# A change to a kernel

A Trainium2 kernel in raw Bass. Each change is traced through the code before it is run; then its result is given, and at the end why.

## The inputs

From the reference program:

~~~python
kernel_name = 'mk_adaln_ffn_d1_seqx_r2_3c370b'
_drawn_inputs = setup_inputs
def setup_inputs(seed: int=0):
    np.random.seed(seed)
    _w = jnp.asarray
    def _rec_inputs():
        import jax
        import jax.numpy as jnp
        _rk = jax.random.key(seed)
        x = -0.0003929 + 0.9999 * jax.random.normal(jax.random.fold_in(_rk, 1), (128, 128, 512), jnp.float32)
        _lenS = 128 - jax.random.randint(jax.random.fold_in(_rk, 7), (128,), 0, max(1, 128 // 4) + 1, jnp.int32)
        _lenS2 = 128 - jax.random.randint(jax.random.fold_in(_rk, 8), (128,), 0, max(1, 128 // 4) + 1, jnp.int32)
        itok_B_0_63 = jax.random.randint(jax.random.fold_in(_rk, 11), (128,), 0, 64, jnp.int32)
        return (x, itok_B_0_63)
    x, itok_B_0_63 = _rec_inputs()
    def _L0_cond_setup():
        import jax, jax.numpy as jnp
        import numpy as np
        NUM_CATEGORIES = 64
        INPUT_DIM = 512
        HIDDEN_DIM = 512
        B = 128
        S = 64
        key = jax.random.key(seed)
        kx, kc, kw = jax.random.split(key, 3)
        x = jax.random.normal(kx, (B, S, INPUT_DIM), dtype=jnp.float32)
        cat_ids = jax.random.randint(kc, (B,), 0, NUM_CATEGORIES, dtype=jnp.int32)
        W = 0.02 * jax.random.normal(kw, (NUM_CATEGORIES, INPUT_DIM, HIDDEN_DIM), dtype=jnp.float32)
        b = jnp.zeros((NUM_CATEGORIES, HIDDEN_DIM), dtype=jnp.float32)
        return {'x': x, 'cat_ids': cat_ids, 'W': W, 'b': b}
    _L0_cond_all = _L0_cond_setup()
    _L0_cond_in = {k: v for k, v in _L0_cond_all.items() if k in ('W', 'b')}
    del _L0_cond_all
    def _L0_ffn_setup():
        import jax, jax.numpy as jnp
        import numpy as np
        EPS = 1e-08
        key = jax.random.key(seed)
        kx, kw = jax.random.split(key)
        x = jax.random.normal(kx, (8, 2048, 512), dtype=jnp.float32)
        weight = jax.random.normal(kw, (512, 512), dtype=jnp.float32) * (1.0 / np.sqrt(512))
        return {'x': x, 'weight': weight}
    _L0_ffn_all = _L0_ffn_setup()
    _L0_ffn_in = {k: v for k, v in _L0_ffn_all.items() if k in ('weight',)}
    del _L0_ffn_all
    return {'x': x, 'itok_B_0_63': itok_B_0_63, 'L0_cond_W': _L0_cond_in['W'], 'L0_cond_b': _L0_cond_in['b'], 'L0_ffn_weight': _L0_ffn_in['weight']}
def setup_inputs(seed=0):
    import zlib
    import numpy as np
    out = dict(_drawn_inputs(seed))
    spreads = {'L0_cond_b': (0.0, 0.1)}
    factors = {}
    for name, (base, spread) in spreads.items():
        noise = np.random.default_rng([zlib.crc32(name.encode()), seed]).standard_normal(out[name].shape)
        drawn = base * np.exp(spread * noise) if base else spread * noise
        out[name] = jnp.asarray(drawn.astype(out[name].dtype))
    for name, factor in factors.items():
        out[name] = (out[name] * factor).astype(out[name].dtype)
    return out
~~~

## The kernel

This version passes the check below.

~~~python
import concourse.bass as bass
from concourse import mybir
from contextlib import ExitStack
F32 = mybir.dt.float32
F32R = mybir.dt.float32r
BF16 = mybir.dt.bfloat16
I32 = mybir.dt.int32
I16 = mybir.dt.int16
ALU = mybir.AluOpType
ACT = mybir.ActivationFunctionType
AX = mybir.AxisListType
P = 128
EPS = 1e-8
LEVELS = 127.0
HALF_OFFSET = 2.0**14
ROUNDER = 1.5 * 2.0**23 + HALF_OFFSET
NEW, W_OFFSET, BIAS_OFFSET, CATEGORY, COLUMNS = 0, 1, 2, 3, 4
def adaln_ffn(nc, xx, itok, cond_w, cond_b, ffn_t, out):
    B, S, D = out.shape
    C, _, W_FREE = cond_w.shape
    H = cond_b.shape[1]
    O = ffn_t.shape[1] // (H // P)
    KD, KH = D // P, H // P
    assert B == P and S == P and O == D and W_FREE == KD * H
    U = 8
    W_RING, BIAS_RING, XT_RING, Q_RING, STAT_RING = 4, 8, 4, 4, 4
    COND_BANKS, PS_RING = 4, 2
    LO_AHEAD, HI_AHEAD, W_AHEAD, XX_AHEAD = 3, 4, 6, 4
    X_AHEAD, SEED_AHEAD, Y_BEHIND, STORE_BEHIND = 2, 2, 2, 3
    PIECES = 2
    PIECE = W_FREE // PIECES
    BUSY = 12
    ctx = ExitStack()
    with ctx:
        def sb(name, shape, dt=F32):
            return ctx.enter_context(nc.sbuf_tensor("sb_" + name, shape, dt))
        def sem(name):
            return ctx.enter_context(nc.semaphore(name))
        w_raw = sb("w_raw", [P, W_RING * W_FREE])
        w_hi = sb("w_hi", [P, W_RING * W_FREE], F32R)
        w_lo = sb("w_lo", [P, W_RING * W_FREE], F32R)
        bias = sb("bias", [P, BIAS_RING * H])
        x_both = sb("x_both", [P, U, 2 * D])
        xT_hi = sb("xT_hi", [P, XT_RING, D], F32R)
        xT_lo = sb("xT_lo", [P, XT_RING, D], F32R)
        a_rounded = sb("a_rounded", [P, Q_RING, H])
        aT = sb("aT", [P, Q_RING, H], BF16)
        absmax = sb("absmax", [P, STAT_RING])
        a_step = sb("a_step", [P, STAT_RING])
        a_inv = sb("a_inv", [P, STAT_RING])
        y_scale = sb("y_scale", [P, STAT_RING])
        ident = sb("ident", [P, P])
        ident_bf = sb("ident_bf", [P, P], BF16)
        ones = sb("ones", [P, P])
        zeros = sb("zeros", [P, H], BF16)
        rounder = sb("rounder", [P, 1])
        free_index = sb("free_index", [P, P])
        part_index = sb("part_index", [P, 1])
        cat_row_i = sb("cat_row_i", [P, B], I32)
        cat_col_i = sb("cat_col_i", [P, 1], I32)
        cat_row = sb("cat_row", [P, B])
        cat_col = sb("cat_col", [P, 1])
        key_row = sb("key_row", [P, B])
        key_col = sb("key_col", [P, 1])
        key_below = sb("key_below", [P, B])
        cat_below = sb("cat_below", [P, B])
        first_ids = sb("first_ids", [1, 3], I32)
        n_below = sb("n_below", [P, 1])
        rank = sb("rank", [P, 1])
        is_first = sb("is_first", [P, 1], BF16)
        later_cat = sb("later_cat", [P, B], BF16)
        place = sb("place", [P, B], BF16)
        cat_col_bf = sb("cat_col_bf", [P, 1], BF16)
        part_index_bf = sb("part_index_bf", [P, 1], BF16)
        n_cats_below = sb("n_cats_below", [P, 1], I32)
        slots = sb("slots", [P, 2], I32)
        w_offset_col = sb("w_offset_col", [P, 1], BF16)
        bias_offset_col = sb("bias_offset_col", [P, 1], BF16)
        table = sb("table", [1, B, COLUMNS], I32)
        element_table = sb("element_table", [1, B], I32)
        ffn_raw = sb("ffn_raw", [P, KH * O])
        ffn_abs = sb("ffn_abs", [P, KH * O], BF16)
        ffn_sum = sb("ffn_sum", [P, 1])
        w_scale = sb("w_scale", [P, 1])
        w_step = sb("w_step", [P, 1])
        half_up = sb("half_up", [P, 1])
        half_down = sb("half_down", [P, 1])
        ffn_minus = sb("ffn_minus", [P, KH * O], BF16)
        ffnT = sb("ffnT", [P, KH, O], BF16)
        marks = sb("marks", [P, 1])
        def ps(name, dt=F32, n=512):
            return ctx.enter_context(nc.psum_tensor("ps_" + name, [P, n], dt))
        cond_ps = [ps(f"cond{n}") for n in range(COND_BANKS)]
        y_ps = [ps(f"y{n}") for n in range(PS_RING)]
        aT_ps = [ps(f"aT{n}", BF16, 1024) for n in range(PS_RING)]
        cat_row_loaded = sem("cat_row_loaded")
        cat_col_loaded = sem("cat_col_loaded")
        ffn_loaded = sem("ffn_loaded")
        xT0_loaded = sem("xT0_loaded")
        w0_loaded = [sem(f"w0_loaded{k}") for k in range(KD)]
        bias0_loaded = sem("bias0_loaded")
        x_loaded = [sem(f"x_loaded{n}") for n in range(U)]
        w_loaded = [sem(f"w_loaded{n}") for n in range(U)]
        stored = [sem(f"stored{n}") for n in range(U)]
        consts_done = sem("consts_done")
        start_dve = sem("start_dve")
        first_there = sem("first_there")
        placed = sem("placed")
        offsets_there = sem("offsets_there")
        ffn_summed = sem("ffn_summed")
        ffn_sum_mm_done = sem("ffn_sum_mm_done")
        ffn_scaled = sem("ffn_scaled")
        ffn_minus_done = sem("ffn_minus_done")
        ffn_ternary = sem("ffn_ternary")
        table_done = sem("table_done")
        elements_done = sem("elements_done")
        counts_mm_done = sem("counts_mm_done")
        elements_mm_done = sem("elements_mm_done")
        table_mm_done = sem("table_mm_done")
        banks_opened = sem("banks_opened")
        w0_hi_done = sem("w0_hi_done")
        w0_lo_done = sem("w0_lo_done")
        x_taken = sem("x_taken")
        absmax_taken = sem("absmax_taken")
        x_hi_done = sem("x_hi_done")
        x_lo_done = sem("x_lo_done")
        w_hi_done = sem("w_hi_done")
        w_lo_done = sem("w_lo_done")
        bias_seeded = sem("bias_seeded")
        cond_mm_done = sem("cond_mm_done")
        absmax_done = sem("absmax_done")
        a_step_done = sem("a_step_done")
        a_inv_done = sem("a_inv_done")
        y_scale_done = sem("y_scale_done")
        a_rounded_done = sem("a_rounded_done")
        aT_done = sem("aT_done")
        aT_moved = sem("aT_moved")
        y_mm_done = sem("y_mm_done")
        y_done = sem("y_done")
        block = ctx.enter_context(nc.Block())
        def row_of(eng, step, first, n):
            _, values = nc.values_load_multi_w_load_instructions(
                table[0:1, bass.ds(step, 1), first:first + n].rearrange("a s c -> a (s c)"),
                engines=[eng.engine], skip_runtime_bounds_check_because=
                "the table's entries are clamped or ranks among 128 when it is computed")
            return values
        def bounded(eng, value, most):
            return nc.s_assert_within(value, 0, most, skip_runtime_bounds_check_because=
                                      "the table's entries are clamped categories, ranks and slots")
        def element_of(eng, step):
            _, (element,) = nc.values_load_multi_w_load_instructions(
                element_table[0:1, bass.ds(step, 1)], engines=[eng.engine],
                skip_runtime_bounds_check_because="the elements of the table are ranks among 128")
            return bounded(eng, element, B - 1)
        def w_slot(eng, step):
            new, offset = row_of(eng, step, NEW, 2)
            return bounded(eng, new, 1), bounded(eng, offset, (W_RING - 1) * W_FREE)
        def over_steps(eng, body):
            for u in range(U):
                body(0, u, True, False)
            with eng.Fori(1, B // U - 1) as group:
                r0 = eng.snap(group * U)
                for u in range(U):
                    body(r0, u, False, False)
            for u in range(U):
                body(B - U, u, False, True)
        def x_landed(step, n):
            return (step - n) * (16 // U) + 16
        def w_landed(step, n):
            return (step - n) * (32 // U) + (0 if n == 0 else 32)
        @block.sync
        def _(sp):
            sp.dma_start(cat_row_i[:, :], itok.rearrange("(a b) -> a b", a=1).to_broadcast([P, B])).then_inc(cat_row_loaded, 16)
            sp.dma_start(cat_col_i[:, :], itok.rearrange("(p a) -> p a", a=1)).then_inc(cat_col_loaded, 16)
            sp.dma_start(ffn_raw[:, :], ffn_t[:, :]).then_inc(ffn_loaded, 16)
            def store(step, n):
                element = element_of(sp, step)
                sp.wait_ge(y_done, step + 1)
                sp.dma_start(out[bass.ds(element, 1), :, :].rearrange("a s o -> (a s) o"),
                             x_both[:, n, 0:O]).then_inc(stored[n], 16)
            def load_x(element, n):
                sp.dma_start(x_both[:, n, :],
                             xx[bass.ds(element, 1), :, :].rearrange("a s d -> (a s) d")).then_inc(x_loaded[n], 16)
            def load_w(step, n, freed):
                new, w_offset, bias_offset, category = row_of(sp, step, NEW, 4)
                new = bounded(sp, new, 1)
                w_offset = bounded(sp, w_offset, (W_RING - 1) * W_FREE)
                bias_offset = bounded(sp, bias_offset, (BIAS_RING - 1) * H)
                category = bounded(sp, category, C - 1)
                with sp.If(new > 0):
                    if freed is not None:
                        sp.wait_ge(w_lo_done, freed)
                    sp.dma_start(w_raw[:, bass.ds(w_offset, W_FREE)],
                                 cond_w[bass.ds(category, 1), :, :].rearrange("c p f -> (c p) f"),
                                 ).then_inc(w_loaded[n], 16)
                    sp.dma_start(bias[:, bass.ds(bias_offset, H)],
                                 cond_b[bass.ds(category, 1), :].to_broadcast([P, H])).then_inc(w_loaded[n], 16)
                with sp.Else():
                    sp.sem_inc(w_loaded[n], 32)
            sp.wait_ge(first_there, 1)
            _, (category, _, element) = nc.values_load_multi_w_load_instructions(
                first_ids[0:1, 0:3], engines=[sp.engine], skip_runtime_bounds_check_because=
                "a clamped category, and an element among 128")
            element = bounded(sp, element, B - 1)
            category = bounded(sp, category, C - 1)
            sp.dma_start(x_both[:, 0, D:2 * D],
                         xx[bass.ds(element, 1), :, D:2 * D].rearrange("a s d -> (a s) d")).then_inc(xT0_loaded, 16)
            for k in range(KD):
                sp.dma_start(w_raw[:, k * H:(k + 1) * H],
                             cond_w[bass.ds(category, 1), :, k * H:(k + 1) * H].rearrange("c p f -> (c p) f"),
                             ).then_inc(w0_loaded[k], 16)
                if k == 0:
                    sp.dma_start(bias[:, 0:H], cond_b[bass.ds(category, 1), :].to_broadcast([P, H])
                                 ).then_inc(bias0_loaded, 16)
            sp.dma_start(x_both[:, 0, 0:D],
                         xx[bass.ds(element, 1), :, 0:D].rearrange("a s d -> (a s) d")).then_inc(x_loaded[0], 16)
            sp.wait_ge(elements_done, 1)
            load_x(element_of(sp, 1), 1)
            sp.wait_ge(table_done, 1)
            for step in range(1, W_RING):
                load_w(step, step, None)
                if step + 1 < XX_AHEAD:
                    load_x(element_of(sp, step + 1), step + 1)
            for step in range(W_RING, W_AHEAD):
                if step == W_RING:
                    sp.wait_ge(w0_lo_done, KD)
                load_w(step, step, None if step == W_RING else PIECES * (step - W_RING))
            def body(r0, u, first, last):
                r = r0 + u
                if not first or u >= STORE_BEHIND:
                    store(r - STORE_BEHIND, (u - STORE_BEHIND) % U)
                if not last or u + XX_AHEAD < U:
                    n = (u + XX_AHEAD) % U
                    element = element_of(sp, r + XX_AHEAD)
                    if not first or u + XX_AHEAD >= U:
                        sp.wait_ge(stored[n], (r + XX_AHEAD - U - n) * (16 // U) + 16)
                    load_x(element, n)
                if not last or u + W_AHEAD < U:
                    load_w(r + W_AHEAD, (u + W_AHEAD) % U, (r + W_AHEAD - W_RING) * PIECES)
            over_steps(sp, body)
            for u in range(U - STORE_BEHIND, U):
                store(B - U + u, u)
            for n in range(U):
                sp.wait_ge(stored[n], 16 * (B // U))
        @block.gpsimd
        def _(pool):
            pool.memset(ident[:, :], 1.0).then_inc(consts_done, 1)
            pool.memset(ones[:, :], 1.0).then_inc(consts_done, 1)
            pool.memset(rounder[:, :], ROUNDER).then_inc(consts_done, 1)
            pool.iota(free_index[:, :], [[1, P]], base=0, channel_multiplier=0,
                      allow_small_or_imprecise_dtypes=True).then_inc(consts_done, 1)
            pool.iota(part_index[:, :], [[1, 1]], base=0, channel_multiplier=1,
                      allow_small_or_imprecise_dtypes=True).then_inc(consts_done, 1)
            pool.memset(zeros[:, :], 0.0).then_inc(consts_done, 1)
            pool.wait_ge(consts_done, 6)
            pool.affine_select(out=ident[:, :], in_=ident[:, :], compare_op=ALU.is_equal, fill=0.0,
                               base=0, pattern=[[-1, P]], channel_multiplier=1).then_inc(consts_done, 1)
            def split_x(step, n):
                if n == 0 and type(step) is int and step == 0:
                    pool.wait_ge(xT0_loaded, 16)
                else:
                    pool.wait_ge(x_loaded[n], x_landed(step, n))
                    pool.sem_inc(x_taken, 1)
                m = n % XT_RING
                pool.tensor_copy(xT_hi[:, m, :], x_both[:, n, D:2 * D]).then_inc(x_hi_done, 1)
                pool.wait_ge(x_hi_done, step + 1)
                pool.tensor_tensor(xT_lo[:, m, :], x_both[:, n, D:2 * D], xT_hi[:, m, :].bitcast(F32),
                                   ALU.subtract).then_inc(x_lo_done, 1)
            for step in range(X_AHEAD):
                split_x(step, step)
            def body(r0, u, first, last):
                r = r0 + u
                if not last or u + X_AHEAD < U:
                    if not first or u + X_AHEAD >= XT_RING:
                        pool.wait_ge(cond_mm_done, r + X_AHEAD - XT_RING + 1)
                    split_x(r + X_AHEAD, (u + X_AHEAD) % U)
                s = u % STAT_RING
                if first and u == 0:
                    pool.wait_ge(ffn_scaled, 1)
                pool.wait_ge(absmax_done, r + 1)
                pool.sem_inc(absmax_taken, 1)
                pool.tensor_scalar(y_scale[:, s:s + 1], absmax[:, s:s + 1], EPS, w_step[:, 0:1],
                                   ALU.add, ALU.mult).then_inc(y_scale_done, 1)
            over_steps(pool, body)
        @block.scalar
        def _(act):
            def bias_slot(step):
                (bias_offset,) = row_of(act, step, BIAS_OFFSET, 1)
                return bounded(act, bias_offset, (BIAS_RING - 1) * H)
            def seed(bias_offset, n):
                act.activation(cond_ps[n % COND_BANKS][:, :], bias[:, bass.ds(bias_offset, H)],
                               ACT.Copy).then_inc(bias_seeded, 1)
            def split_high(new, offset, step, n):
                with act.If(new > 0):
                    act.wait_ge(w_loaded[n], w_landed(step, n))
                    for piece in range(PIECES):
                        at = offset + piece * PIECE
                        act.activation(w_hi[:, bass.ds(at, PIECE)], w_raw[:, bass.ds(at, PIECE)],
                                       ACT.Copy).then_inc(w_hi_done, 1)
                with act.Else():
                    if type(step) is not int or step > 1:
                        act.wait_ge(w_hi_done, (step - 1) * PIECES)
                    act.sem_inc(w_hi_done, PIECES)
            act.wait_ge(consts_done, 3)
            act.activation(marks[:, 0:1], rounder[:, :], ACT.Abs)
            act.wait_ge(elements_mm_done, 1)
            act.activation(element_table[:, :], y_ps[1][0:1, 0:B], ACT.Copy).then_inc(elements_done, 1)
            act.wait_ge(ffn_loaded, 16)
            act.activation(ffn_abs[:, :], ffn_raw[:, :], ACT.Abs,
                           accum_out=ffn_sum[:, 0:1]).then_inc(ffn_summed, 1)
            for k in range(KD):
                act.wait_ge(w0_loaded[k], 16)
                act.activation(w_hi[:, k * H:(k + 1) * H], w_raw[:, k * H:(k + 1) * H],
                               ACT.Copy).then_inc(w0_hi_done, 1)
                if k == 0:
                    act.wait_ge(banks_opened, COND_BANKS)
                    act.wait_ge(bias0_loaded, 16)
                    seed(0, 0)
            act.wait_ge(table_done, 1)
            for step in range(1, HI_AHEAD):
                new, offset = w_slot(act, step)
                if step < SEED_AHEAD:
                    bias_offset = bias_slot(step)
                split_high(new, offset, step, step)
                if step < SEED_AHEAD:
                    act.wait_ge(w_loaded[step], 32)
                    seed(bias_offset, step)
            def move(step, n, first):
                act.wait_ge(aT_done, step + 1)
                if not first or n >= Q_RING:
                    act.wait_ge(y_mm_done, step - Q_RING + 1)
                act.activation(aT[:, n % Q_RING, :], aT_ps[n % PS_RING][:, 0:H].bitcast(I16), ACT.Copy,
                               bias=-HALF_OFFSET).then_inc(aT_moved, 1)
            def body(r0, u, first, last):
                r = r0 + u
                if not first or u:
                    move(r - 1, (u - 1) % U, first)
                if not first or u >= Q_RING:
                    act.wait_ge(aT_done, r - Q_RING + 1)
                act.wait_ge(a_inv_done, r + 1)
                act.activation(a_rounded[:, u % Q_RING, :], cond_ps[u % COND_BANKS][:, :], ACT.Identity,
                               bias=rounder[:, 0:1], scale=a_inv[:, u % STAT_RING:u % STAT_RING + 1]).then_inc(a_rounded_done, 1)
                if last and u == U - 1:
                    move(r, u, False)
                if not last or u + SEED_AHEAD < U:
                    bias_offset = bias_slot(r + SEED_AHEAD)
                    n = (u + SEED_AHEAD) % U
                    act.wait_ge(w_loaded[n], w_landed(r + SEED_AHEAD, n))
                    seed(bias_offset, n)
                if not last or u + HI_AHEAD < U:
                    new, offset = w_slot(act, r + HI_AHEAD)
                    split_high(new, offset, r + HI_AHEAD, (u + HI_AHEAD) % U)
            over_steps(act, body)
        @block.vector
        def _(dve):
            begun = [0]
            def begin(instruction):
                begun[0] += 1
                instruction.then_inc(start_dve, 1)
            def done():
                dve.wait_ge(start_dve, begun[0])
            dve.wait_ge(cat_row_loaded, 16)
            begin(dve.tensor_scalar(cat_row[:, :], cat_row_i[:, :], 0.0, float(C - 1), ALU.max, ALU.min))
            dve.wait_ge(consts_done, 7)
            done()
            begin(dve.scalar_tensor_tensor(key_row[:, :], cat_row[:, :], float(B), free_index[:, :], ALU.mult, ALU.add))
            begin(dve.tensor_reduce(first_ids[0:1, 0:1], cat_row[0:1, :], AX.X, ALU.min))
            done()
            begin(dve.tensor_reduce(first_ids[0:1, 1:2], key_row[0:1, :], AX.X, ALU.min))
            done()
            dve.tensor_scalar(first_ids[0:1, 2:3], first_ids[0:1, 1:2], B - 1, None, ALU.bitwise_and).then_inc(first_there, 1)
            dve.wait_ge(cat_col_loaded, 16)
            begin(dve.tensor_scalar(cat_col[:, :], cat_col_i[:, :], 0.0, float(C - 1), ALU.max, ALU.min))
            done()
            begin(dve.scalar_tensor_tensor(key_col[:, :], cat_col[:, :], float(B), part_index[:, :], ALU.mult, ALU.add))
            begin(dve.tensor_scalar(cat_below[:, :], cat_row[:, :], cat_col[:, 0:1], None, ALU.is_lt))
            begin(dve.tensor_scalar(later_cat[:, :], cat_row[:, :], cat_col[:, 0:1], None, ALU.is_gt))
            done()
            begin(dve.tensor_copy(cat_col_bf[:, :], cat_col[:, :]))
            begin(dve.tensor_copy(part_index_bf[:, :], part_index[:, :]))
            begin(dve.tensor_scalar(key_below[:, :], key_row[:, :], key_col[:, 0:1], None, ALU.is_lt))
            begin(dve.tensor_reduce(n_below[:, :], cat_below[:, :], AX.X, ALU.add))
            done()
            begin(dve.tensor_reduce(rank[:, :], key_below[:, :], AX.X, ALU.add))
            done()
            begin(dve.tensor_tensor(is_first[:, :], rank[:, :], n_below[:, :], ALU.is_equal))
            begin(dve.tensor_scalar(place[:, :], free_index[:, :], rank[:, 0:1], None, ALU.is_equal))
            done()
            dve.sem_inc(placed, 1)
            dve.wait_ge(counts_mm_done, 1)
            begin(dve.tensor_copy(n_cats_below[:, :], y_ps[0][:, 0:1]))
            done()
            begin(dve.tensor_scalar(slots[:, 0:1], n_cats_below[:, :], W_RING - 1, None, ALU.bitwise_and))
            begin(dve.tensor_scalar(slots[:, 1:2], n_cats_below[:, :], BIAS_RING - 1, None, ALU.bitwise_and))
            done()
            begin(dve.tensor_scalar(w_offset_col[:, :], slots[:, 0:1], float(W_FREE), None, ALU.mult))
            begin(dve.tensor_scalar(bias_offset_col[:, :], slots[:, 1:2], float(H), None, ALU.mult))
            begin(dve.tensor_copy(ident_bf[:, :], ident[:, :]))
            done()
            dve.sem_inc(offsets_there, 1)
            dve.wait_ge(table_mm_done, 1)
            dve.tensor_copy(table[:, :, :].rearrange("a b c -> a (b c)"), cond_ps[COND_BANKS - 1][0:1, :]).then_inc(table_done, 1)
            for k in range(KD):
                dve.wait_ge(w0_hi_done, k + 1)
                dve.tensor_tensor(w_lo[:, k * H:(k + 1) * H], w_raw[:, k * H:(k + 1) * H],
                                  w_hi[:, k * H:(k + 1) * H].bitcast(F32), ALU.subtract).then_inc(w0_lo_done, 1)
            def split_low(new, offset, step):
                with dve.If(new > 0):
                    for piece in range(PIECES):
                        at = offset + piece * PIECE
                        dve.wait_ge(w_hi_done, (step - 1) * PIECES + piece + 1)
                        dve.tensor_tensor(w_lo[:, bass.ds(at, PIECE)], w_raw[:, bass.ds(at, PIECE)],
                                          w_hi[:, bass.ds(at, PIECE)].bitcast(F32), ALU.subtract).then_inc(w_lo_done, 1)
                with dve.Else():
                    if type(step) is not int or step > 1:
                        dve.wait_ge(w_lo_done, (step - 1) * PIECES)
                    dve.sem_inc(w_lo_done, PIECES)
            dve.wait_ge(table_done, 1)
            for step in range(1, LO_AHEAD):
                new, offset = w_slot(dve, step)
                split_low(new, offset, step)
            def ternary_begin():
                dve.wait_ge(ffn_sum_mm_done, 1)
                begin(dve.tensor_scalar(w_scale[:, :], y_ps[0][:, 8:9], 1.0 / (O * H), EPS, ALU.mult, ALU.add))
                done()
                begin(dve.tensor_scalar(half_up[:, :], w_scale[:, :], 0.5, None, ALU.mult))
                begin(dve.tensor_scalar(half_down[:, :], w_scale[:, :], -0.5, None, ALU.mult))
                dve.tensor_scalar(w_step[:, :], w_scale[:, :], 1.0 / LEVELS, None, ALU.mult).then_inc(ffn_scaled, 1)
                done()
                dve.tensor_scalar(ffn_minus[:, :], ffn_raw[:, :], half_down[:, 0:1], None,
                                  ALU.is_lt).then_inc(ffn_minus_done, 1)
            def ternary_end():
                dve.wait_ge(ffn_minus_done, 1)
                dve.scalar_tensor_tensor(ffnT[:, :, :].rearrange("p k o -> p (k o)"), ffn_raw[:, :], half_up[:, 0:1],
                                         ffn_minus[:, :], ALU.is_gt, ALU.subtract).then_inc(ffn_ternary, 1)
            def result(step, n):
                s = n % STAT_RING
                dve.wait_ge(y_mm_done, step + 1)
                dve.wait_ge(y_scale_done, step + 1)
                dve.scalar_tensor_tensor(x_both[:, n, 0:O], y_ps[n % PS_RING][:, :], y_scale[:, s:s + 1],
                                         x_both[:, n, 0:D], ALU.mult, ALU.add).then_inc(y_done, 1)
            def body(r0, u, first, last):
                r = r0 + u
                s = u % STAT_RING
                dve.wait_ge(cond_mm_done, r + 1)
                dve.tensor_reduce(absmax[:, s:s + 1], cond_ps[u % COND_BANKS][:, :], AX.X, ALU.max,
                                  apply_absolute_value=True).then_inc(absmax_done, 1)
                dve.wait_ge(absmax_done, r + 1)
                dve.tensor_scalar(a_step[:, s:s + 1], absmax[:, s:s + 1], EPS, 1.0 / LEVELS,
                                  ALU.add, ALU.mult).then_inc(a_step_done, 1)
                dve.wait_ge(a_step_done, r + 1)
                dve.reciprocal(a_inv[:, s:s + 1], a_step[:, s:s + 1]).then_inc(a_inv_done, 1)
                if first and u == 0:
                    ternary_begin()
                elif first and u == 1:
                    ternary_end()
                else:
                    if first and u == Y_BEHIND:
                        dve.wait_ge(x_loaded[0], 16)
                    result(r - Y_BEHIND, (u - Y_BEHIND) % U)
                if not last or u + LO_AHEAD < U:
                    new, offset = w_slot(dve, r + LO_AHEAD)
                    split_low(new, offset, r + LO_AHEAD)
            over_steps(dve, body)
            for u in range(U - Y_BEHIND, U):
                result(B - U + u, u)
        @block.tensor
        def _(pe):
            def open_bank(n):
                pe.matmul(cond_ps[n][:, :], zeros[:, 0:P], zeros[:, :], start=True, stop=True,
                          skip_group_check=True).then_inc(banks_opened, 1)
            pe.wait_ge(consts_done, 6)
            for n in range(COND_BANKS - 1):
                open_bank(n)
            pe.wait_ge(placed, 1)
            pe.matmul(y_ps[0][:, 0:1], later_cat[:, :], is_first[:, :], start=True, stop=True).then_inc(counts_mm_done, 1)
            pe.matmul(y_ps[1][0:1, 0:B], part_index_bf[:, 0:1], place[:, :], start=True, stop=True).then_inc(elements_mm_done, 1)
            table_ps = cond_ps[COND_BANKS - 1][0:1, :].rearrange("a (b c) -> a b c", c=COLUMNS)
            pe.matmul(table_ps[:, :, NEW], is_first[:, 0:1], place[:, :], start=True, stop=False, skip_group_check=True)
            pe.matmul(table_ps[:, :, CATEGORY], cat_col_bf[:, 0:1], place[:, :], start=False, stop=False, skip_group_check=True)
            pe.wait_ge(offsets_there, 1)
            pe.matmul(table_ps[:, :, W_OFFSET], w_offset_col[:, 0:1], place[:, :], start=False, stop=False, skip_group_check=True)
            pe.matmul(table_ps[:, :, BIAS_OFFSET], bias_offset_col[:, 0:1], place[:, :], start=False, stop=True,
                      skip_group_check=True).then_inc(table_mm_done, 1)
            def keep_busy(n):
                for _ in range(n):
                    pe.matmul(y_ps[1][:, :], zeros[:, 0:P], zeros[:, :], start=True, stop=True)
            pe.wait_ge(elements_done, 1)
            keep_busy(BUSY // 2)
            pe.wait_ge(table_done, 1)
            open_bank(COND_BANKS - 1)
            pe.wait_ge(ffn_summed, 1)
            pe.matmul(y_ps[0][:, 8:9], ones[:, :], ffn_sum[:, :], start=True, stop=True).then_inc(ffn_sum_mm_done, 1)
            keep_busy(BUSY - BUSY // 2)
            def second_product(step, n, first):
                pe.wait_ge(aT_moved, step + 1)
                if first and n == 0:
                    pe.wait_ge(ffn_ternary, 1)
                if not first or n >= PS_RING:
                    pe.wait_ge(y_done, step - PS_RING + 1)
                for k in range(KH):
                    last_mm = pe.matmul(y_ps[n % PS_RING][:, :], aT[:, n % Q_RING, k * P:(k + 1) * P],
                                        ffnT[:, k, :], start=(k == 0), stop=(k == KH - 1))
                last_mm.then_inc(y_mm_done, 1)
            def a_transpose(step, n, first):
                pe.wait_ge(a_rounded_done, step + 1)
                if not first or n >= PS_RING:
                    pe.wait_ge(aT_moved, step - PS_RING + 1)
                low = a_rounded[:, n % Q_RING, :].bitcast(BF16).rearrange("p (h two) -> p h two", two=2)
                for k in range(KH):
                    last_t = pe.transpose(aT_ps[n % PS_RING][:, k * P:(k + 1) * P],
                                          low[:, k * P:(k + 1) * P, 0], ident_bf[:, :])
                last_t.then_inc(aT_done, 1)
            def body(r0, u, first, last):
                r = r0 + u
                _, offset = w_slot(pe, r)
                start = first and u == 0
                pe.wait_ge(x_lo_done, r + 1)
                pe.wait_ge(bias_seeded, r + 1)
                n = u % XT_RING
                for k in range(KD):
                    if start:
                        pe.wait_ge(w0_lo_done, k + 1)
                    elif k * PIECES % KD == 0:
                        pe.wait_ge(w_lo_done, (r - 1) * PIECES + k * PIECES // KD + 1)
                    x_hi_k = xT_hi[:, n, k * P:(k + 1) * P]
                    x_lo_k = xT_lo[:, n, k * P:(k + 1) * P]
                    w_hi_k = w_hi[:, bass.ds(offset + k * H, H)]
                    w_lo_k = w_lo[:, bass.ds(offset + k * H, H)]
                    ps_cond = cond_ps[u % COND_BANKS][:, :]
                    pe.matmul(ps_cond, x_hi_k, w_hi_k, start=False, stop=False, skip_group_check=True)
                    pe.matmul(ps_cond, x_hi_k, w_lo_k, start=False, stop=False, skip_group_check=True)
                    last_mm = pe.matmul(ps_cond, x_lo_k, w_hi_k, start=False, stop=(k == KD - 1), skip_group_check=True)
                last_mm.then_inc(cond_mm_done, 1)
                if not first or u >= 1:
                    a_transpose(r - 1, (u - 1) % U, first)
                if not first or u >= Y_BEHIND:
                    second_product(r - Y_BEHIND, (u - Y_BEHIND) % U, first)
                if last and u == U - 1:
                    second_product(r - 1, u - 1, False)
                    a_transpose(r, u, False)
                    second_product(r, u, False)
            over_steps(pe, body)
def kernel(x, itok_B_0_63, L0_cond_W, L0_cond_b, L0_ffn_weight):
    import numpy as np
    import concourse.bacc as bacc
    from concourse.bass_utils import run_bass_kernel_spmd
    nc = bacc.Bacc("TRN2", target_bir_lowering=False, num_devices=1)
    x, w, ffn = np.asarray(x), np.asarray(L0_cond_W), np.asarray(L0_ffn_weight)
    B, S, D = x.shape
    C, _, H = w.shape
    O = ffn.shape[0]
    x_t = x.reshape(B, S, D // P, P).transpose(0, 3, 2, 1).reshape(B, P, D // P * S)
    w_rows = w.reshape(C, D // P, P, H).transpose(0, 2, 1, 3).reshape(C, P, D // P * H)
    ffn_rows = ffn.T.reshape(H // P, P, O).transpose(1, 0, 2).reshape(P, H // P * O)
    arrays, args = {}, []
    given = {"xx": np.concatenate([x, x_t], axis=2), "itok": itok_B_0_63, "cond_w": w_rows, "cond_b": L0_cond_b, "ffn_t": ffn_rows}
    for name, a in given.items():
        a = np.ascontiguousarray(a)
        arrays[name] = a
        args.append(nc.dram_tensor(name, a.shape, mybir.dt.from_np(a.dtype), kind="ExternalInput").ap())
    out = nc.dram_tensor("out", x.shape, mybir.dt.float32, kind="ExternalOutput").ap()
    adaln_ffn(nc, *args, out)
    return run_bass_kernel_spmd(nc, [arrays], core_ids=[0]).results[0]["out"]
~~~

## The check

Each version is built for the chip and then run in the instruction-level simulator with its race detector on. The run must end, and the outputs must be finite and agree with the reference within bounds. A version can fail by a data race, a semaphore race, a deadlock, NaN or inf, wrong values, a read of memory that it has not written, or a refusal by the build. The simulator fills memory that was never written with NaN and refuses most reads of bytes that still belong to an earlier tile. The race detector takes semaphore waits and drains, with what follows from them, as order. Queue order serves between TensorE's matmuls and transposes, except in the row-tile case below; on another engine it does not order a compute instruction's write after an earlier compute instruction's read, whatever the distance. It also counts as data races, when nothing orders them, two engines on one PSUM bank and 32-partition quadrant, reads included; two matmuls from different row tiles of one tiling mode into one bank and quadrant; and two Pool instructions in which different Q7 cores both read or both write the same 16 partitions, the cores being counted from each operand's start partition. A wait on an engine's compute instruction covers its earlier compute instructions. Most reads of SBUF or PSUM bytes last written under another tensor's name are refused, padding included.

## Change 1, to the kernel above

~~~diff
--- before.py
+++ after.py
@@ -14,19 +14,19 @@
 LEVELS = 127.0
 HALF_OFFSET = 2.0**14
 ROUNDER = 1.5 * 2.0**23 + HALF_OFFSET
-NEW, W_OFFSET, BIAS_OFFSET, CATEGORY, COLUMNS = 0, 1, 2, 3, 4
+NEW, W_OFFSET, CATEGORY, COLUMNS = 0, 1, 2, 4
 def adaln_ffn(nc, xx, itok, cond_w, cond_b, ffn_t, out):
     B, S, D = out.shape
     C, _, W_FREE = cond_w.shape
     H = cond_b.shape[1]
     O = ffn_t.shape[1] // (H // P)
     KD, KH = D // P, H // P
-    assert B == P and S == P and O == D and W_FREE == KD * H
+    assert B == P and S == P and O == D and 2 * C == P and W_FREE == KD * H
     U = 8
-    W_RING, BIAS_RING, XT_RING, Q_RING, STAT_RING = 4, 8, 4, 4, 4
+    W_RING, XT_RING, Q_RING, STAT_RING = 4, 4, 4, 4
     COND_BANKS, PS_RING = 4, 2
     LO_AHEAD, HI_AHEAD, W_AHEAD, XX_AHEAD = 3, 4, 6, 4
-    X_AHEAD, SEED_AHEAD, Y_BEHIND, STORE_BEHIND = 2, 2, 2, 3
+    X_AHEAD, Y_BEHIND, STORE_BEHIND = 2, 2, 3
     PIECES = 2
     PIECE = W_FREE // PIECES
     BUSY = 12
@@ -39,7 +39,12 @@
         w_raw = sb("w_raw", [P, W_RING * W_FREE])
         w_hi = sb("w_hi", [P, W_RING * W_FREE], F32R)
         w_lo = sb("w_lo", [P, W_RING * W_FREE], F32R)
-        bias = sb("bias", [P, BIAS_RING * H])
+        bias_raw = sb("bias_raw", [P, H])
+        bias_parts = sb("bias_parts", [P, H], F32R)
+        bias_high = sb("bias_high", [P, H], F32R)
+        chosen = sb("chosen", [P, B])
+        chosen_now = sb("chosen_now", [P, XT_RING], F32R)
+        part_category = sb("part_category", [P, 1])
         x_both = sb("x_both", [P, U, 2 * D])
         xT_hi = sb("xT_hi", [P, XT_RING, D], F32R)
         xT_lo = sb("xT_lo", [P, XT_RING, D], F32R)
@@ -73,9 +78,8 @@
         cat_col_bf = sb("cat_col_bf", [P, 1], BF16)
         part_index_bf = sb("part_index_bf", [P, 1], BF16)
         n_cats_below = sb("n_cats_below", [P, 1], I32)
-        slots = sb("slots", [P, 2], I32)
+        slots = sb("slots", [P, 1], I32)
         w_offset_col = sb("w_offset_col", [P, 1], BF16)
-        bias_offset_col = sb("bias_offset_col", [P, 1], BF16)
         table = sb("table", [1, B, COLUMNS], I32)
         element_table = sb("element_table", [1, B], I32)
         ffn_raw = sb("ffn_raw", [P, KH * O])
@@ -98,7 +102,12 @@
         ffn_loaded = sem("ffn_loaded")
         xT0_loaded = sem("xT0_loaded")
         w0_loaded = [sem(f"w0_loaded{k}") for k in range(KD)]
-        bias0_loaded = sem("bias0_loaded")
+        bias_loaded = sem("bias_loaded")
+        bias_high_done = sem("bias_high_done")
+        bias_low_done = sem("bias_low_done")
+        chosen_mm_done = sem("chosen_mm_done")
+        chosen_done = sem("chosen_done")
+        chosen_moved = sem("chosen_moved")
         x_loaded = [sem(f"x_loaded{n}") for n in range(U)]
         w_loaded = [sem(f"w_loaded{n}") for n in range(U)]
         stored = [sem(f"stored{n}") for n in range(U)]
@@ -117,7 +126,6 @@
         counts_mm_done = sem("counts_mm_done")
         elements_mm_done = sem("elements_mm_done")
         table_mm_done = sem("table_mm_done")
-        banks_opened = sem("banks_opened")
         w0_hi_done = sem("w0_hi_done")
         w0_lo_done = sem("w0_lo_done")
         x_taken = sem("x_taken")
@@ -126,7 +134,6 @@
         x_lo_done = sem("x_lo_done")
         w_hi_done = sem("w_hi_done")
         w_lo_done = sem("w_lo_done")
-        bias_seeded = sem("bias_seeded")
         cond_mm_done = sem("cond_mm_done")
         absmax_done = sem("absmax_done")
         a_step_done = sem("a_step_done")
@@ -167,12 +174,14 @@
         def x_landed(step, n):
             return (step - n) * (16 // U) + 16
         def w_landed(step, n):
-            return (step - n) * (32 // U) + (0 if n == 0 else 32)
+            return (step - n) * (16 // U) + (0 if n == 0 else 16)
         @block.sync
         def _(sp):
             sp.dma_start(cat_row_i[:, :], itok.rearrange("(a b) -> a b", a=1).to_broadcast([P, B])).then_inc(cat_row_loaded, 16)
             sp.dma_start(cat_col_i[:, :], itok.rearrange("(p a) -> p a", a=1)).then_inc(cat_col_loaded, 16)
             sp.dma_start(ffn_raw[:, :], ffn_t[:, :]).then_inc(ffn_loaded, 16)
+            for part in range(2):
+                sp.dma_start(bias_raw[part * C:(part + 1) * C, :], cond_b[:, :]).then_inc(bias_loaded, 16)
             def store(step, n):
                 element = element_of(sp, step)
                 sp.wait_ge(y_done, step + 1)
@@ -182,10 +191,9 @@
                 sp.dma_start(x_both[:, n, :],
                              xx[bass.ds(element, 1), :, :].rearrange("a s d -> (a s) d")).then_inc(x_loaded[n], 16)
             def load_w(step, n, freed):
-                new, w_offset, bias_offset, category = row_of(sp, step, NEW, 4)
+                new, w_offset, category = row_of(sp, step, NEW, 3)
                 new = bounded(sp, new, 1)
                 w_offset = bounded(sp, w_offset, (W_RING - 1) * W_FREE)
-                bias_offset = bounded(sp, bias_offset, (BIAS_RING - 1) * H)
                 category = bounded(sp, category, C - 1)
                 with sp.If(new > 0):
                     if freed is not None:
@@ -193,10 +201,8 @@
                     sp.dma_start(w_raw[:, bass.ds(w_offset, W_FREE)],
                                  cond_w[bass.ds(category, 1), :, :].rearrange("c p f -> (c p) f"),
                                  ).then_inc(w_loaded[n], 16)
-                    sp.dma_start(bias[:, bass.ds(bias_offset, H)],
-                                 cond_b[bass.ds(category, 1), :].to_broadcast([P, H])).then_inc(w_loaded[n], 16)
                 with sp.Else():
-                    sp.sem_inc(w_loaded[n], 32)
+                    sp.sem_inc(w_loaded[n], 16)
             sp.wait_ge(first_there, 1)
             _, (category, _, element) = nc.values_load_multi_w_load_instructions(
                 first_ids[0:1, 0:3], engines=[sp.engine], skip_runtime_bounds_check_because=
@@ -209,9 +215,6 @@
                 sp.dma_start(w_raw[:, k * H:(k + 1) * H],
                              cond_w[bass.ds(category, 1), :, k * H:(k + 1) * H].rearrange("c p f -> (c p) f"),
                              ).then_inc(w0_loaded[k], 16)
-                if k == 0:
-                    sp.dma_start(bias[:, 0:H], cond_b[bass.ds(category, 1), :].to_broadcast([P, H])
-                                 ).then_inc(bias0_loaded, 16)
             sp.dma_start(x_both[:, 0, 0:D],
                          xx[bass.ds(element, 1), :, 0:D].rearrange("a s d -> (a s) d")).then_inc(x_loaded[0], 16)
             sp.wait_ge(elements_done, 1)
@@ -284,12 +287,6 @@
             over_steps(pool, body)
         @block.scalar
         def _(act):
-            def bias_slot(step):
-                (bias_offset,) = row_of(act, step, BIAS_OFFSET, 1)
-                return bounded(act, bias_offset, (BIAS_RING - 1) * H)
-            def seed(bias_offset, n):
-                act.activation(cond_ps[n % COND_BANKS][:, :], bias[:, bass.ds(bias_offset, H)],
-                               ACT.Copy).then_inc(bias_seeded, 1)
             def split_high(new, offset, step, n):
                 with act.If(new > 0):
                     act.wait_ge(w_loaded[n], w_landed(step, n))
@@ -305,6 +302,9 @@
             act.activation(marks[:, 0:1], rounder[:, :], ACT.Abs)
             act.wait_ge(elements_mm_done, 1)
             act.activation(element_table[:, :], y_ps[1][0:1, 0:B], ACT.Copy).then_inc(elements_done, 1)
+            act.wait_ge(bias_loaded, 32)
+            act.activation(bias_high[:, :], bias_raw[:, :], ACT.Copy).then_inc(bias_high_done, 1)
+            act.activation(bias_parts[0:C, :], bias_raw[0:C, :], ACT.Copy).then_inc(bias_high_done, 1)
             act.wait_ge(ffn_loaded, 16)
             act.activation(ffn_abs[:, :], ffn_raw[:, :], ACT.Abs,
                            accum_out=ffn_sum[:, 0:1]).then_inc(ffn_summed, 1)
@@ -312,19 +312,10 @@
                 act.wait_ge(w0_loaded[k], 16)
                 act.activation(w_hi[:, k * H:(k + 1) * H], w_raw[:, k * H:(k + 1) * H],
                                ACT.Copy).then_inc(w0_hi_done, 1)
-                if k == 0:
-                    act.wait_ge(banks_opened, COND_BANKS)
-                    act.wait_ge(bias0_loaded, 16)
-                    seed(0, 0)
             act.wait_ge(table_done, 1)
             for step in range(1, HI_AHEAD):
                 new, offset = w_slot(act, step)
-                if step < SEED_AHEAD:
-                    bias_offset = bias_slot(step)
                 split_high(new, offset, step, step)
-                if step < SEED_AHEAD:
-                    act.wait_ge(w_loaded[step], 32)
-                    seed(bias_offset, step)
             def move(step, n, first):
                 act.wait_ge(aT_done, step + 1)
                 if not first or n >= Q_RING:
@@ -342,11 +333,6 @@
                                bias=rounder[:, 0:1], scale=a_inv[:, u % STAT_RING:u % STAT_RING + 1]).then_inc(a_rounded_done, 1)
                 if last and u == U - 1:
                     move(r, u, False)
-                if not last or u + SEED_AHEAD < U:
-                    bias_offset = bias_slot(r + SEED_AHEAD)
-                    n = (u + SEED_AHEAD) % U
-                    act.wait_ge(w_loaded[n], w_landed(r + SEED_AHEAD, n))
-                    seed(bias_offset, n)
                 if not last or u + HI_AHEAD < U:
                     new, offset = w_slot(act, r + HI_AHEAD)
                     split_high(new, offset, r + HI_AHEAD, (u + HI_AHEAD) % U)
@@ -391,15 +377,22 @@
             begin(dve.tensor_copy(n_cats_below[:, :], y_ps[0][:, 0:1]))
             done()
             begin(dve.tensor_scalar(slots[:, 0:1], n_cats_below[:, :], W_RING - 1, None, ALU.bitwise_and))
-            begin(dve.tensor_scalar(slots[:, 1:2], n_cats_below[:, :], BIAS_RING - 1, None, ALU.bitwise_and))
             done()
             begin(dve.tensor_scalar(w_offset_col[:, :], slots[:, 0:1], float(W_FREE), None, ALU.mult))
-            begin(dve.tensor_scalar(bias_offset_col[:, :], slots[:, 1:2], float(H), None, ALU.mult))
+            begin(dve.tensor_scalar(part_category[:, :], part_index[:, :], float(C), float(-C), ALU.is_ge, ALU.mult))
             begin(dve.tensor_copy(ident_bf[:, :], ident[:, :]))
             done()
             dve.sem_inc(offsets_there, 1)
+            begin(dve.tensor_tensor(part_category[:, :], part_category[:, :], part_index[:, :], ALU.add))
+            done()
+            dve.wait_ge(chosen_mm_done, 1)
+            dve.tensor_scalar(chosen[:, :], y_ps[0][:, P:P + B], part_category[:, 0:1], None,
+                              ALU.is_equal).then_inc(chosen_done, 1)
             dve.wait_ge(table_mm_done, 1)
             dve.tensor_copy(table[:, :, :].rearrange("a b c -> a (b c)"), cond_ps[COND_BANKS - 1][0:1, :]).then_inc(table_done, 1)
+            dve.wait_ge(bias_high_done, 1)
+            dve.tensor_tensor(bias_parts[C:P, :], bias_raw[C:P, :], bias_high[C:P, :].bitcast(F32),
+                              ALU.subtract).then_inc(bias_low_done, 1)
             for k in range(KD):
                 dve.wait_ge(w0_hi_done, k + 1)
                 dve.tensor_tensor(w_lo[:, k * H:(k + 1) * H], w_raw[:, k * H:(k + 1) * H],
@@ -466,21 +459,17 @@
                 result(B - U + u, u)
         @block.tensor
         def _(pe):
-            def open_bank(n):
-                pe.matmul(cond_ps[n][:, :], zeros[:, 0:P], zeros[:, :], start=True, stop=True,
-                          skip_group_check=True).then_inc(banks_opened, 1)
-            pe.wait_ge(consts_done, 6)
-            for n in range(COND_BANKS - 1):
-                open_bank(n)
             pe.wait_ge(placed, 1)
             pe.matmul(y_ps[0][:, 0:1], later_cat[:, :], is_first[:, :], start=True, stop=True).then_inc(counts_mm_done, 1)
             pe.matmul(y_ps[1][0:1, 0:B], part_index_bf[:, 0:1], place[:, :], start=True, stop=True).then_inc(elements_mm_done, 1)
             table_ps = cond_ps[COND_BANKS - 1][0:1, :].rearrange("a (b c) -> a b c", c=COLUMNS)
             pe.matmul(table_ps[:, :, NEW], is_first[:, 0:1], place[:, :], start=True, stop=False, skip_group_check=True)
             pe.matmul(table_ps[:, :, CATEGORY], cat_col_bf[:, 0:1], place[:, :], start=False, stop=False, skip_group_check=True)
+            pe.matmul(table_ps[:, :, COLUMNS - 1], part_index_bf[:, 0:1], place[:, :], start=False, stop=False, skip_group_check=True)
+            pe.matmul(y_ps[0][:, P:P + B], cat_col_bf[:, 0:1].to_broadcast([P, P]), place[:, :],
+                      start=True, stop=True).then_inc(chosen_mm_done, 1)
             pe.wait_ge(offsets_there, 1)
-            pe.matmul(table_ps[:, :, W_OFFSET], w_offset_col[:, 0:1], place[:, :], start=False, stop=False, skip_group_check=True)
-            pe.matmul(table_ps[:, :, BIAS_OFFSET], bias_offset_col[:, 0:1], place[:, :], start=False, stop=True,
+            pe.matmul(table_ps[:, :, W_OFFSET], w_offset_col[:, 0:1], place[:, :], start=False, stop=True,
                       skip_group_check=True).then_inc(table_mm_done, 1)
             def keep_busy(n):
                 for _ in range(n):
@@ -488,7 +477,6 @@
             pe.wait_ge(elements_done, 1)
             keep_busy(BUSY // 2)
             pe.wait_ge(table_done, 1)
-            open_bank(COND_BANKS - 1)
             pe.wait_ge(ffn_summed, 1)
             pe.matmul(y_ps[0][:, 8:9], ones[:, :], ffn_sum[:, :], start=True, stop=True).then_inc(ffn_sum_mm_done, 1)
             keep_busy(BUSY - BUSY // 2)
@@ -516,7 +504,12 @@
                 _, offset = w_slot(pe, r)
                 start = first and u == 0
                 pe.wait_ge(x_lo_done, r + 1)
-                pe.wait_ge(bias_seeded, r + 1)
+                if start:
+                    pe.wait_ge(bias_high_done, 2)
+                    pe.wait_ge(bias_low_done, 1)
+                pe.wait_ge(chosen_moved, r + 1)
+                pe.matmul(cond_ps[u % COND_BANKS][:, :], chosen_now[:, u % XT_RING:u % XT_RING + 1].to_broadcast([P, P]),
+                          bias_parts[:, :], start=True, stop=False, skip_group_check=True)
                 n = u % XT_RING
                 for k in range(KD):
                     if start:
~~~

### Trace

1. The diff, in order.
 - Constants: table fields become NEW 0, W_OFFSET 1, CATEGORY 2, with COLUMNS still 4. The bias ring and SEED_AHEAD go. `2 * C == P` is asserted.
 - SBUF: `bias` is replaced by `bias_raw`, `bias_parts`, `bias_high`, `chosen`, `chosen_now`, `part_category`. `slots` narrows and `bias_offset_col` goes.
 - Semaphores: `bias0_loaded`, `banks_opened`, `bias_seeded` go. `bias_loaded`, `bias_high_done`, `bias_low_done`, `chosen_mm_done`, `chosen_done`, `chosen_moved` come.
 - `w_landed` counts 16 per step.
 - SP: two bias loads at the start; `load_w` reads three fields and issues one DMA; the first bias DMA goes.
 - ACT: seeds go, two bias copies come.
 - DVE: `part_category`, `chosen` from `y_ps[0][:, P:P+B]`, `bias_parts[C:P]`.
 - PE: open_bank goes; a table column 3 matmul and a matmul into `y_ps[0]` come; each step opens its bank with a bias matmul on `chosen_now`.

2. `w_landed`. Slot n=1: step 1 gives 0*2+16=16; step 9 gives 8*2+16=32; step 121 gives 120*2+16=256. Increments on slot 1 are 16 per visit: 16, 32, ..., 16*16=256. Slot 0 gets no load for step 0, so step 8 gives 8*2=16, its first increment, and step 120 gives 240, the fifteenth. The counts agree. The Else branch adds 16, matching one DMA.

3. Table columns. `row_of(sp, step, NEW, 3)` reads columns 0, 1, 2 as new, w_offset, category, which matches the constants. `first_ids` is unpacked separately and is unchanged. Does the DVE copy of all 512 words in bank cond3 meet an unwritten word? Column 3 is written by the `COLUMNS - 1` matmul, so all four columns of the partition-0 row are written. NEW has start=True, which clears the bits, and the other columns overwrite, as the Trainium skill's PSUM page states. This closes.

4. Bias split. `bias_raw` is written by two DMAs of 64 partitions, 32 increments in all, and ACT waits for 32. `bias_high` is full; `bias_parts[0:C]` is the high half. DVE waits for `bias_high_done` 1, the first ACT copy, and writes partitions 64 to 127 of `bias_parts`; ACT's second copy covers 0 to 63, disjoint. PE waits for 2 and 1. Both inputs of the DVE subtract start at partition 64. The bytes and orders agree.

5. `part_category`. `(part_index >= 64) * -64` comes first, then `done()`, then the add of `part_index`, then `done()`. Partition 5 gives 5, partition 70 gives 6. Correct and ordered.

6. The chosen product. `cat_col_bf[:, 0:1].to_broadcast([P, P])` against `place` gives, on each output partition, the category at each sorted step. `cat_col_bf` and `place` were both written before `dve.sem_inc(placed, 1)`. The values are right. The output is 128 fp32 columns at 128 to 255, in the same 2 KiB bank as `y_ps[0][:, 0:1]`.

7. Who else uses bank y0 at that time? PE order after `pe.wait_ge(placed, 1)` is: counts into `y_ps[0][:, 0:1]` with `counts_mm_done`, elements into `y_ps[1]`, NEW, CATEGORY, column 3, then the chosen matmul into `y_ps[0][:, P:P + B]`. The next PE wait is `pe.wait_ge(offsets_there, 1)`, placed after it. DVE order is: `dve.wait_ge(counts_mm_done, 1)`, then `tensor_copy(n_cats_below[:, :], y_ps[0][:, 0:1])`, reading the same bank on all four quadrants.

8. Is the copy ordered with the chosen matmul? The copy follows the counts matmul through `counts_mm_done` only. For the matmul to follow the copy, PE would need to wait on something DVE raises after it. `offsets_there` is such a signal, but its wait stands after the chosen matmul. For the copy to follow the matmul, DVE would need `chosen_mm_done`, whose wait stands many instructions after the copy. Neither path exists. The columns differ, 0 against 128 to 255, but the Trainium skill's PSUM page says any two engines in one bank and quadrant collide even on disjoint columns, and the check counts that as a race. The old code's next write to bank y0 was the ffn sum, after `table_done`, hence after the copy. This is a fault in the new placement.

9. Later users of bank y0. The ffn sum matmul waits for `table_done`; DVE raises it on a compute instruction after the `chosen` read, and a wait on an engine's compute instruction covers its earlier compute instructions. That pair is ordered. The cond3 bank: the first bias matmul into it comes after PE waited for `table_done`, so the table copy is past.

10. Bank reuse without the seed. At step 4, bank cond0 gets a start=True matmul. Readers of step 0 there are DVE absmax and ACT `a_rounded`. PE at iteration 3 ran `second_product(1)`, which waited for `aT_moved` 2; ACT raised that after rounding step 0, which itself waited for `a_inv_done` 1, after absmax 0. This closes.

11. `chosen_now` and `chosen_moved`. PE runs `pe.wait_ge(chosen_moved, r + 1)`, at r=0 needing 1. Every increment among the printed lines was searched for: Pool's block has no changed line, and ACT and DVE raise `chosen_done` and others but never `chosen_moved`. The hunk offsets also agree (209 to 215, then 284 to 287; 391 to 377, then 466 to 459), leaving no hidden insertion. `chosen_now` has no writer and `chosen_done` no waiter. So PE stays at the first body step for ever, `cond_mm_done` never rises, and DVE, ACT, Pool and SP stall behind it. The unwritten `chosen_now` is never reached because the wait blocks before the read.

12. Weighing. Two faults stand. The missing increment hangs the run in body step 0. The bank y0 pair lies in the set-up, before any body step, and is unordered on every schedule. Since the race detector works during the run, the bank conflict is met first; if it were only reported for a finished run, the hang would show instead. The forecast is a data race on PSUM bank y0 between the `n_cats_below` copy and the chosen matmul.

Verdict before the run: it fails with a data race (chance of passing: 2 in 100).

### Result

The version failed with a data race.

~~~text
PsumBankConflict: PSUM bank conflict (core 0): DVE READ(ps_y0) and the earlier PE WRITE(ps_y0) both use PSUM bank 4, partitions 0-31, and nothing orders them: the earlier instruction is PE instruction #6 and engine DVE is only synchronized with PE instructions through #1.
Prior Instruction I-3583 :  PE Matmult out=[dt.float32@ps_y0_set+128:[[512, 128], [1, 128]]] in=[dt.bfloat16@sb_place_set:[[128, 128], [1, 128]], dt.bfloat16@sb_cat_col_bf_set:[[1, 128], [0, 128]]] start_tensor_calc=True stop_tensor_calc=True tile_size=(128, 128) tile_position=(0, 0)  update:S[chosen_mm_done]++1
Current Instruction I-2417 : DVE TensorCopy wait:S[counts_mm_done]>=1 out=[dt.int32@sb_n_cats_below_set:[[1, 128], [1, 1]]] in=[dt.float32@ps_y0_set:[[512, 128], [1, 1]]]  update:S[start_dve]++1
~~~

## Trying a fix

Step 8 found it: the DVE read of `ps_y0`, synchronized with PE only through #1, meets PE #6, the `chosen_mm_done` matmul, in bank 4. That matmul must follow `offsets_there`. Step 11's missing `chosen_now` writer is also mended, in `split_x`, where the ring's wait stands.

~~~diff
--- before.py
+++ after.py
@@ -270,4 +270,6 @@
                 pool.tensor_tensor(xT_lo[:, m, :], x_both[:, n, D:2 * D], xT_hi[:, m, :].bitcast(F32),
                                    ALU.subtract).then_inc(x_lo_done, 1)
+                pool.tensor_copy(chosen_now[:, m:m + 1], chosen[:, bass.ds(step, 1)]).then_inc(chosen_moved, 1)
+            pool.wait_ge(chosen_done, 1)
             for step in range(X_AHEAD):
                 split_x(step, step)
@@ -467,7 +469,7 @@
             pe.matmul(table_ps[:, :, CATEGORY], cat_col_bf[:, 0:1], place[:, :], start=False, stop=False, skip_group_check=True)
             pe.matmul(table_ps[:, :, COLUMNS - 1], part_index_bf[:, 0:1], place[:, :], start=False, stop=False, skip_group_check=True)
+            pe.wait_ge(offsets_there, 1)
             pe.matmul(y_ps[0][:, P:P + B], cat_col_bf[:, 0:1].to_broadcast([P, P]), place[:, :],
                       start=True, stop=True).then_inc(chosen_mm_done, 1)
-            pe.wait_ge(offsets_there, 1)
             pe.matmul(table_ps[:, :, W_OFFSET], w_offset_col[:, 0:1], place[:, :], start=False, stop=True,
                       skip_group_check=True).then_inc(table_mm_done, 1)
~~~

`offsets_there` follows the `n_cats_below` copy, and DVE raises it before waiting for `chosen_mm_done`, so no cycle arises. Pool raises `chosen_moved` once per step; its `cond_mm_done` wait frees each of the four columns of `chosen_now`. The risks are the register-held slice of `chosen` on Pool and the bias matmul, which runs for the first time. Both forms resemble lines that already build, so a pass is likely. Chance of passing: 80 in 100.

The patched version passed the check.

The run confirms both mends together, not apart; the patched version was not run on a chip. The patch cures the fault. The product now also waits for the offset arithmetic, so it gives up its overlap with that. A set-up place in `cond_ps[0]`, unused until the body, should also do. One phrase is false: "in `split_x`, where the ring's wait stands". The `cond_mm_done` wait stands in Pool's `body`, before the `split_x` call.

## Why change 1 failed

The deciding rule, that two engines on one bank and quadrant need an order even in disjoint columns, is in the check and the Trainium skill's PSUM page. Before the change, PE's next write to that bank was the ffn sum, behind `table_done`.

The page reports `PSUM_COLLISION` and wrong reads for simultaneous access, so on a chip the copy could return wrong values and the run could end with that error when the two overlap (not run).

The trace in hindsight. The forecast was right, by the real cause. Steps 7 and 8 decided it.

One phrase in step 11 is false: "ACT and DVE raise `chosen_done`". Only DVE raises it, on the `chosen` compare. The step's finding survives, since no line of the failing version raises `chosen_moved` or writes `chosen_now`.

The result settles step 12's doubt: the conflict was reported before any hang. The hang of step 11 itself was not run. The patched version does not have it: Pool waits for `chosen_done`, copies a column into `chosen_now` at each step and raises `chosen_moved`.

To carry over. When an access is placed in spare columns of a PSUM bank, check that every other engine's access to the same bank and 32-partition quadrant, reads included, is ordered with it by waits or drains and what follows from them, since disjoint columns do not separate them.
